# A change to a kernel

A Trainium2 kernel in raw Bass. Each change is traced through the code before it is run; then its result is given, and at the end why.

## The inputs

From the reference program:

~~~python
kernel_name = 'mk_xattn_ffn_d1_seqx_r4_6b7252'
~~~

The reference program's inputs, by name, type and shape:

~~~text
x: float32 [2, 512, 1024]
ctx_4096: float32 [2, 1024, 1024]
L0_xattn_x1_scale: float32 [1]
L0_xattn_x1_zp: float32 [1]
L0_xattn_x2_scale: float32 [1]
L0_xattn_x2_zp: float32 [1]
L0_ffn_gate_w: float32 [8, 1024]
L0_ffn_base_w: float32 [1024, 1024]
L0_ffn_base_b: float32 [1024]
L0_ffn_lora_A: float32 [8, 16, 1024]
L0_ffn_lora_B: float32 [8, 1024, 16]
~~~

## The kernel

This version passes the check below. Parts that the changes do not touch are left out, as marked.

~~~python
from contextlib import ExitStack
import concourse.bass as bass
from concourse import mybir
F32 = mybir.dt.float32
F32R = mybir.dt.float32r
F16 = mybir.dt.float16
I16 = mybir.dt.int16
U16 = mybir.dt.uint16
U8 = mybir.dt.uint8
U32 = mybir.dt.uint32
ALU = mybir.AluOpType
ACT = mybir.ActivationFunctionType
P = 128
HALF = 512
CENTRE = 128.0
QMAX = 255.0
BYTE_ONE = 1024.0
EPS = 1e-5
SCALING = 2.0
RING = 4
QSLOTS = 3
VEC_SCALED = (2, 5)
def xattn_ffn(nc, x, ctx, scales, w_t, ag_t, b_t, base_b, out):
    NB, S, D = x.shape
    S2 = ctx.shape[1]
    TILES = NB * S // P
    TPB = S // P
    KT = D // P
    CT = S2 // P
    AG = ag_t.shape[1] // KT
    ER = b_t.shape[0]
    E = AG - ER
    R = ER // E
    assert ER == P and D == 2 * HALF and CT == KT and TPB == RING and TILES == 2 * TPB
    x_d = x.rearrange("b (t p) d -> (b t) p d", p=P)
    out_d = out.rearrange("b (t p) d -> (b t) p d", p=P)
    ctx_d = ctx.rearrange("b (k p) d -> (b k) p d", p=P)
    w_d = w_t.rearrange("(k p) o -> k p o", p=P)
    place = [(nc.sbuf_base + 63) // 64 * 64]
    def sb(name, shape, dt, at=None):
        size = mybir.dt.size(dt)
        for n in shape[1:]:
            size *= n
        where = place[0] if at is None else at
        if at is None:
            place[0] += (size + 31) // 32 * 32
        return nc.alloc_sbuf_tensor_at(name, shape, dt, offset=where)
    with ExitStack() as stack:
        def psum(name, shape, dt=F32):
            return stack.enter_context(nc.psum_tensor(name, shape, dt))
        def sem(name):
            return stack.enter_context(nc.semaphore(name))
        x_sb = sb("x_sb", [P, TILES, D], F32)
        ring_at = place[0]
        ring = sb("ring", [P, RING, D], F32)
# ... lines 56 to 73 left out
        qx = sb("qx", [P, 2, D], I16)
        c1 = sb("c1", [P, 4, D], F16)
        c1t = sb("c1t", [P, 4, KT, P], F16)
        junk = sb("junk", [P, D], F16)
        zfix = sb("zfix", [P, D], F32)
        csum = sb("csum", [P, D], F16)
        ident_f = sb("ident_f", [P, P], F32)
# ... lines 81 to 99 left out
        qb = sb("qb", [P, TILES], F32)
        rowsum = sb("rowsum", [P, TILES], F32)
        rowfix = sb("rowfix", [P, TILES], F32)
        low_g = sb("low_g", [P, AG], F32)
        top = sb("top", [P, 8], F32)
# ... lines 105 to 109 left out
        assert place[0] <= nc.sbuf_usable_end
        ps_even = [psum(f"ps_even{h}", [P, HALF]) for h in range(2)]
        ps_odd = [psum(f"ps_odd{h}", [P, HALF]) for h in range(2)]
        ps_att = [psum(f"ps_att{h}", [P, HALF]) for h in range(2)]
        ps_t = psum("ps_t", [P, HALF])
        ps_g = psum("ps_g", [P, HALF])
        ffn_bank = [ps_odd, ps_even]
        LAST = TILES - 1
        last_piece = [(ps_even[0], 0, HALF), (ps_even[1], HALF, HALF // 2), (ps_att[0], HALF + HALF // 2, HALF // 2)]
        def att_bank(t):
            return ps_odd if t == 1 else ps_even if t == 2 else ps_att
        def y_bank(t, g):
            return ps_g if (t, g) == (0, 1) else ps_t
        ps_th = ps_t[:, :].bitcast(F16)
        def first_bank(h):
            return (ps_t, ps_odd[0])[h][:, :].bitcast(F16)
        low_t = ps_g[:, HALF - P:HALF]
        x_in = [sem(f"x_in{t}") for t in range(TILES)]
        spare_in = [sem(f"spare_in{k}") for k in range(TPB)]
# ... lines 129 to 134 left out
        consts = sem("consts")
        row_ready = sem("row_ready")
        q_spread = sem("q_spread")
        q_taken = sem("q_taken")
        q_ready = sem("q_ready")
        ss_ready = sem("ss_ready")
        dve_step = sem("dve_step")
        pool_step = sem("pool_step")
        var_ready = [sem(f"var_ready{i}") for i in range(2)]
        rstd_ready = sem("rstd_ready")
        qa_ready = sem("qa_ready")
        qb_ready = sem("qb_ready")
        qx_ready = [sem(f"qx_ready{t}") for t in range(TILES)]
        bytes_ready = sem("bytes_ready")
        c1_ready = sem("c1_ready")
        c1t_psum = sem("c1t_psum")
        c1t_in = {t: sem(f"c1t_in{t}") for t in range(TPB, TILES)}
        c1t_ready = sem("c1t_ready")
        planes_ready = sem("planes_ready")
        planes_in = {t: sem(f"planes_in{t}") for t in range(TPB, TILES)}
        words_ready = sem("words_ready")
        rowsum_ready = sem("rowsum_ready")
        rowfix_ready = sem("rowfix_ready")
        cact_ready = sem("cact_ready")
        cvec_ready = sem("cvec_ready")
        c2_ready = sem("c2_ready")
        csum_ready = sem("csum_ready")
        colsum_psum = sem("colsum_psum")
        zfix_ready = sem("zfix_ready")
        zfix_added = {t: sem(f"zfix_added{t}") for t in range(2, TILES)}
        x1_first = sem("x1_first")
        att_done = sem("att_done")
        att_taken = sem("att_taken")
        y_ready = sem("y_ready")
        bias_added = [sem(f"bias_added{t}") for t in range(TILES)]
        yt_psum = sem("yt_psum")
        yhi_ready = sem("yhi_ready")
        ylo_ready = sem("ylo_ready")
        ag_hi_ready = sem("ag_hi_ready")
        ag_ready = sem("ag_ready")
        whi_ready = sem("whi_ready")
        wlo_ready = sem("wlo_ready")
        bhi_ready = sem("bhi_ready")
        blo_ready = sem("blo_ready")
        ag_done = sem("ag_done")
        top_ready = sem("top_ready")
        ex_ready = sem("ex_ready")
        loww_ready = sem("loww_ready")
        lowt_psum = sem("lowt_psum")
        lthi_ready = sem("lthi_ready")
        ltlo_ready = sem("ltlo_ready")
        ffn_half = sem("ffn_half")
        ffn_done = sem("ffn_done")
        ffn_third = sem("ffn_third")
        out_ready = sem("out_ready")
        ss, ssd1, ssd2, ssdd = (q_ss[:, i:i + 1] for i in range(4))
        act_scaled = [k for k in range(2 * CT) if k not in VEC_SCALED]
        def context_raw(k):
            return x_sb[:, TPB + k, :] if k < TPB else ring[:, k % RING, :]
        def context_landed(eng, k):
            if k < TPB:
                eng.wait_ge(spare_in[k], 16)
            else:
                eng.wait_ge(ring_in[k % RING], 16 * (k // RING))
        def context_scaled(eng, k):
            if k in VEC_SCALED:
                eng.wait_ge(cvec_ready, VEC_SCALED.index(k) + 1)
            else:
                eng.wait_ge(cact_ready, act_scaled.index(k) + 1)
        def low_bytes(t):
            return c1[:, t, :].bitcast(U8).rearrange("p (d two) -> p d two", two=2)[:, :, 0]
        def rows_of(part, t, k):
            return yt[:, t % 2, part, k, :]
        block = stack.enter_context(nc.Block())
        @block.sync
        def _(sp):
            def load_x(t):
                if t >= TPB:
                    context_scaled(sp, t - TPB)
                if t == TPB:
                    for i in range(2, TPB):
                        sp.wait_ge(zfix_added[i], 16)
                sp.dma_start(x_sb[:, t, :], x_d[t]).then_inc(x_in[t], 16)
            def load_context(k):
                if k < TPB:
                    sp.dma_start(context_raw(k), ctx_d[k]).then_inc(spare_in[k], 16)
                    return
                if k >= 2 * RING:
                    context_scaled(sp, k - RING)
                sp.dma_start(context_raw(k), ctx_d[k]).then_inc(ring_in[k % RING], 16)
            def transpose_c1(t):
                sp.wait_ge(c1_ready, t - TPB + 1)
                sp.wait_ge(att_done, 2 * t - 6)
                sp.dma_start(c1t[:, t % 4], c1[:, t % 4, :], transpose=True).then_inc(c1t_in[t], 16)
            def transpose_y(t):
                sp.wait_ge(planes_ready, t - TPB + 1)
                if t > TPB:
                    sp.wait_ge(words_ready, t - TPB)
                for i in range(2):
                    sp.dma_start(yt_planes[:, i], y_planes[:, i, :], transpose=True).then_inc(planes_in[t], 16)
            def load_ag():
                sp.dma_start(ag_raw[:, :], ag_t).then_inc(ag_in, 16)
            def load_w(k):
                sp.dma_start(w_raw[:, k, :], w_d[k]).then_inc(w_in[k], 16)
            def load_b():
                sp.dma_start(b_raw[:, :], b_t).then_inc(b_in, 16)
            def store_last(p):
                _bank, a, n = last_piece[p]
                sp.wait_ge(out_ready, 2 * LAST + p + 1)
                sp.dma_start(out_d[LAST][:, a:a + n], x_sb[:, LAST, a:a + n]).then_inc(stored, 16)
            def store(t, h):
                cols = slice(h * HALF, (h + 1) * HALF)
                sp.wait_ge(out_ready, 2 * t + h + 1)
                sp.dma_start(out_d[t][:, cols], x_sb[:, t, cols]).then_inc(stored, 16)
            load_x(0)
            load_x(1)
# ... lines 251 to 298 left out
        def _(pool):
            steps = [0]
            def chain(ins):
                steps[0] += 1
                ins.then_inc(pool_step, 1)
                pool.wait_ge(pool_step, steps[0])
# ... lines 305 to 313 left out
            def square_constants():
                pool.wait_ge(q_taken, 1)
                chain(pool.tensor_scalar(q_sq[:, 0:1], q_in[:, 0:1], q_in[:, 0:1], 1.0, ALU.mult, ALU.mult))
                chain(pool.tensor_scalar(q_sq[:, 1:2], q_sq[:, 0:1], EPS, 1.0, ALU.mult, ALU.mult))
            def scale_product():
                pool.wait_ge(q_taken, 1)
                chain(pool.tensor_scalar(ss, q_in[:, 0:1], q_in[:, 2:3], 1.0, ALU.mult, ALU.mult))
            def x_scale(t):
                pool.wait_ge(var_ready[0], t + 1)
                chain(pool.tensor_scalar(r_v[:, 0, t:t + 1], mv[:, 0, t, 1:2], q_sq[:, 0:1], q_sq[:, 1:2],
                                         ALU.mult, ALU.add))
                pool.tensor_tensor(qa[:, t:t + 1], r_v[:, 0, t:t + 1], minus_half[:, :],
                                   ALU.pow).then_inc(qa_ready, 1)
            def rstd_x1(t):
                pool.wait_ge(var_ready[1], t + 1)
                chain(pool.tensor_scalar(r_v[:, 1, t:t + 1], mv[:, 1, t, 1:2], EPS, 1.0, ALU.add, ALU.mult))
                pool.tensor_tensor(rstd[:, 1, t:t + 1], r_v[:, 1, t:t + 1], minus_half[:, :],
                                   ALU.pow).then_inc(rstd_ready, 1)
            def quant_constants():
                pool.wait_ge(q_ready, 1)
                chain(pool.tensor_scalar(ssd1, ss, q_d[:, 1:2], 1.0, ALU.mult, ALU.mult))
                chain(pool.tensor_scalar(ssd2, ss, q_d[:, 3:4], 1.0, ALU.mult, ALU.mult))
                pool.tensor_scalar(ssdd, ssd1, q_d[:, 3:4], float(S2), ALU.mult, ALU.mult).then_inc(ss_ready, 1)
            def add_zfix(t):
                pool.wait_ge(zfix_ready, 2 * (t // TPB) + 2)
                pool.wait_ge(qx_ready[t], 1)
                pool.dma_start(x_sb[:, t, :], zfix[:, :], accum_op=ALU.add).then_inc(zfix_added[t], 16)
            def add_bias(t):
                pool.wait_ge(y_ready, t + 1)
                if t == 0:
                    pool.wait_ge(w_in[KT - 1], 16)
                pool.dma_start(x_sb[:, t, :], base_b.rearrange("(a d) -> a d", a=1).broadcast_to([P, D]),
                               accum_op=ALU.add).then_inc(bias_added[t], 16)
            square_constants()
            x_scale(0)
# ... lines 349 to 353 left out
            rstd_x1(0)
            add_zfix(2)
            add_zfix(3)
            rstd_x1(1)
            add_bias(0)
# ... lines 359 to 363 left out
            rstd_x1(3)
            add_zfix(4)
            add_zfix(5)
            x_scale(6)
            x_scale(7)
            add_bias(3)
            rstd_x1(4)
            rstd_x1(5)
            add_zfix(7)
            add_zfix(6)
            rstd_x1(6)
            add_bias(6)
            rstd_x1(7)
            add_bias(5)
            add_bias(7)
            add_bias(4)
        @block.scalar
        def _(act):
            def scale_context(k):
                act.wait_ge(q_ready, 1)
                context_landed(act, k)
                if k >= QSLOTS:
                    act.wait_ge(c2_ready, k - QSLOTS + 1)
                act.activation(qc[:, k % QSLOTS, :], context_raw(k), ACT.Relu, bias=q_in[:, 3:4],
                               scale=q_rec[:, 2:3]).then_inc(cact_ready, 1)
            def scale_x(t):
                act.wait_ge(qb_ready, t + 1)
                if t < TPB:
                    act.wait_ge(bytes_ready, t + 1)
                    to = low_bytes(t)
                else:
                    if t >= TPB + 2:
                        act.wait_ge(c1_ready, t - TPB - 1)
                    to = qx[:, t % 2, :]
                act.activation(to, x_sb[:, t, :], ACT.Relu, bias=qb[:, t:t + 1],
                               scale=qa[:, t:t + 1]).then_inc(qx_ready[t], 1)
            def take_c1t(t):
                act.wait_ge(c1t_psum, t + 2)
                act.activation(c1t[:, t].rearrange("p k m -> p (k m)"), ps_th, ACT.Copy,
                               bias=-(BYTE_ONE + CENTRE)).then_inc(c1t_ready, 1)
            def zero_point_row(t):
                if t < TPB:
                    act.wait_ge(qx_ready[t], 1 if t else 2)
                else:
                    act.wait_ge(c1_ready, t - TPB + 1)
                act.activation(junk[:, :], c1[:, t % 4, :], ACT.Copy, bias=-(BYTE_ONE + CENTRE) if t < TPB else 0.0,
                               accum_out=rowsum[:, t:t + 1]).then_inc(rowsum_ready, 1)
                if t == 0:
                    act.wait_ge(ss_ready, 1)
                act.wait_ge(rowsum_ready, t + 1)
                act.mul(rowfix[:, t:t + 1], rowsum[:, t:t + 1], ssd2).then_inc(rowfix_ready, 1)
            def zero_point_columns(b):
                act.wait_ge(colsum_psum, b + 1)
                if b == 0:
                    act.wait_ge(ss_ready, 1)
                else:
                    act.wait_ge(x1_first, 2)
                    for t in range(2, TPB):
                        act.wait_ge(zfix_added[t], 16)
                for h in range(2):
                    act.activation(zfix[:, h * HALF:(h + 1) * HALF], ps_even[h][:, :], ACT.Identity, bias=ssdd,
                                   scale=ssd1).then_inc(zfix_ready, 1)
            def split_w_hi(k):
                act.wait_ge(w_in[k], 16)
                act.activation(w_hi[:, k, :], w_raw[:, k, :], ACT.Copy).then_inc(whi_ready, 1)
            def split_b_hi():
                act.wait_ge(b_in, 16)
                act.activation(b_hi[:, :], b_raw[:, :], ACT.Copy).then_inc(bhi_ready, 1)
            def split_ag_hi():
                act.wait_ge(ag_in, 16)
                act.activation(ag[:, :, 0, :], ag_raw[:, :].rearrange("p (k n) -> p k n", k=KT),
                               ACT.Copy).then_inc(ag_hi_ready, 1)
            def halve_y(t):
                act.wait_ge(y_ready, t + 1)
                if t > TPB:
                    act.wait_ge(planes_in[t - 1], 32)
                halves = y[:, :].bitcast(U16).rearrange("p (d two) -> p d two", two=2)
                for i in range(2):
                    ins = act.activation(y_planes[:, i, :], halves[:, :, i], ACT.Copy)
                ins.then_inc(planes_ready, 1)
            def join_y(t):
                act.wait_ge(planes_in[t], 32)
                if t > TPB:
                    act.wait_ge(ylo_ready, 2 * t)
                halves = y_words[:, :].bitcast(U16).rearrange("p (d two) -> p d two", two=2)
                for i in range(2):
                    ins = act.activation(halves[:, :, i], yt_planes[:, i].rearrange("p k m -> p (k m)"), ACT.Copy)
                ins.then_inc(words_ready, 1)
            def split_words_hi(t):
                act.wait_ge(words_ready, t - TPB + 1)
                act.wait_ge(ffn_done, t - 1)
                act.activation(yt[:, t % 2, 0].rearrange("p k m -> p (k m)"), y_words[:, :],
                               ACT.Copy).then_inc(yhi_ready, 2)
            def split_y_hi(t, g):
                act.wait_ge(yt_psum, 2 * t + g + 1)
                if t >= 2:
                    act.wait_ge(ffn_done, t - 1)
                if t == 1:
                    act.wait_ge(ag_ready, 1)
                act.activation(yt[:, t % 2, 0, 4 * g:4 * g + 4, :].rearrange("p k m -> p (k m)"), y_bank(t, g)[:, :],
                               ACT.Copy).then_inc(yhi_ready, 1)
            def exp_gate(t):
                act.wait_ge(top_ready, t + 1)
                act.activation(ex[:, :], top[:, 0:1], ACT.Exp, bias=top[:, 1:2], scale=-1.0).then_inc(ex_ready, 1)
            def split_low_hi(t):
                act.wait_ge(lowt_psum, t + 1)
                if t >= 1:
                    act.wait_ge(ffn_done, t)
                act.activation(lt_hi[:, :], low_t, ACT.Copy).then_inc(lthi_ready, 1)
            act.dma_start(q_one[:, :], scales.rearrange("(a b) -> a b", a=1)).then_inc(q_loaded, 16)
            act.preload_act_table_set("natural_log_exp_and_others")
            act.wait_ge(consts, 1)
            scale_context(0)
            scale_context(1)
            scale_x(1)
            take_c1t(1)
            scale_context(3)
            scale_context(4)
            scale_x(2)
            scale_context(6)
            scale_context(7)
            take_c1t(2)
            zero_point_columns(0)
            scale_x(3)
            split_w_hi(0)
            take_c1t(3)
            split_w_hi(1)
            split_w_hi(2)
            split_y_hi(0, 0)
            split_w_hi(3)
            split_y_hi(0, 1)
            split_ag_hi()
            split_w_hi(4)
            scale_context(8)
            split_w_hi(5)
            split_w_hi(6)
            split_y_hi(1, 0)
            split_w_hi(7)
            split_y_hi(1, 1)
            zero_point_row(0)
            exp_gate(0)
            scale_x(4)
            zero_point_row(1)
            scale_context(9)
            split_b_hi()
            scale_context(10)
            split_low_hi(0)
            scale_context(11)
            exp_gate(1)
            scale_context(12)
            split_y_hi(2, 0)
            scale_context(13)
            scale_context(14)
            split_low_hi(1)
            scale_context(15)
            split_y_hi(2, 1)
            scale_x(5)
# ... lines 521 to 543 left out
            join_y(6)
            split_words_hi(6)
            halve_y(7)
            split_low_hi(5)
            join_y(7)
            exp_gate(6)
            split_words_hi(7)
            split_low_hi(6)
            zero_point_row(6)
            zero_point_row(7)
            exp_gate(7)
            split_low_hi(7)
        @block.vector
        def _(dve):
            steps = [0]
            def chain(ins):
                steps[0] += 1
                ins.then_inc(dve_step, 1)
                dve.wait_ge(dve_step, steps[0])
            def row_of_ones():
                dve.memset(one_row[:, :], 1.0).then_inc(row_ready, 1)
            def take_scales():
                dve.wait_ge(q_spread, 1)
                dve.tensor_copy(q_in[:, :], ps_t[:, 0:4]).then_inc(q_taken, 1)
            def quant_reciprocals():
                dve.wait_ge(q_taken, 1)
                chain(dve.reciprocal(q_rec[:, :], q_in[:, :]))
                dve.tensor_scalar(q_d[:, :], q_in[:, :], -1.0, CENTRE, ALU.mult, ALU.add).then_inc(q_ready, 1)
            def variance(ln, t):
                if ln == 0:
                    dve.wait_ge(x_in[t], 16)
                elif t < 2:
                    dve.wait_ge(x1_first, t + 1)
                else:
                    dve.wait_ge(att_taken, 2 * t + 2)
                dve.bn_stats(stats[:, ln, t, 0, :], x_sb[:, t, 0:HALF]).then_inc(dve_step, 1)
                steps[0] += 1
                chain(dve.bn_stats(stats[:, ln, t, 1, :], x_sb[:, t, HALF:D]))
                dve.bn_aggr(mv[:, ln, t, :], stats[:, ln, t, :, :].rearrange("p a b -> p (a b)")).then_inc(var_ready[ln], 1)
            def x_shift(t):
                dve.wait_ge(qa_ready, t + 1)
                dve.scalar_tensor_tensor(out=qb[:, t:t + 1], in0=mv[:, 0, t, 0:1], scalar=qa[:, t:t + 1],
                                         in1=q_in[:, 1:2], op0=ALU.mult, op1=ALU.subtract,
                                         reverse1=True).then_inc(qb_ready, 1)
            def byte_ones(t):
                dve.memset(c1[:, t, :], BYTE_ONE).then_inc(bytes_ready, 1)
            def quantise_first(h):
                dve.wait_ge(qb_ready, 1)
                dve.wait_ge(bytes_ready, 1)
                cols = slice(h * HALF, (h + 1) * HALF)
                dve.tensor_scalar(low_bytes(0)[:, cols], x_sb[:, 0, cols], qa[:, 0:1], qb[:, 0:1],
                                  ALU.mult, ALU.add).then_inc(qx_ready[0], 1)
            def take_first(h):
                dve.wait_ge(c1t_psum, h + 1)
                dve.tensor_scalar(c1t[:, 0, 4 * h:4 * h + 4].rearrange("p k m -> p (k m)"), first_bank(h)[:, 0:HALF],
                                  -(BYTE_ONE + CENTRE), 1.0, ALU.add, ALU.mult).then_inc(c1t_ready, 1)
            def cut_x(t):
                dve.wait_ge(qx_ready[t], 1)
                dve.wait_ge(c1t_psum, t - 2)
                dve.wait_ge(rowsum_ready, t - 3)
                dve.tensor_scalar(c1[:, t % 4, :], qx[:, t % 2, :], QMAX, -CENTRE,
                                  ALU.min, ALU.add).then_inc(c1_ready, 1)
            def scale_context(k):
                dve.wait_ge(q_ready, 1)
                context_landed(dve, k)
                if k >= QSLOTS:
                    dve.wait_ge(c2_ready, k - QSLOTS + 1)
                dve.tensor_scalar(qc[:, k % QSLOTS, :], context_raw(k), q_rec[:, 2:3], q_in[:, 3:4],
                                   ALU.mult, ALU.add).then_inc(cvec_ready, 1)
            def cut_context(k):
                context_scaled(dve, k)
                if k >= CT:
                    dve.wait_ge(att_done, 2 * TPB)
                    dve.wait_ge(colsum_psum, 1)
                dve.tensor_scalar(c2[:, k % CT, :], qc[:, k % QSLOTS, :], QMAX, -CENTRE,
                                  ALU.min, ALU.add).then_inc(c2_ready, 1)
            def add_attention(t):
                if t == 0:
                    dve.wait_ge(ss_ready, 1)
                elif t > 1:
                    dve.wait_ge(zfix_added[t], 16)
                for h in range(2):
                    dve.wait_ge(att_done, 2 * t + h + 1)
                    cols = slice(h * HALF, (h + 1) * HALF)
                    dve.scalar_tensor_tensor(out=x_sb[:, t, cols], in0=att_bank(t)[h][:, :], scalar=ss,
                                             in1=x_sb[:, t, cols], op0=ALU.mult, op1=ALU.add).then_inc(att_taken, 1)
            def add_zfix(t):
                dve.wait_ge(zfix_ready, 2)
                dve.wait_ge(att_taken, 2 * t + 2)
                dve.tensor_tensor(x_sb[:, t, :], x_sb[:, t, :], zfix[:, :], ALU.add).then_inc(x1_first, 1)
            def sum_context(k):
                a = c2[:, 0, :] if k == 1 else csum[:, :]
                if k > 1:
                    dve.wait_ge(csum_ready, k - 1)
                dve.wait_ge(c2_ready, CT + k + 1)
                dve.tensor_tensor(csum[:, :], a, c2[:, k, :], ALU.add).then_inc(csum_ready, 1)
            def normalise_x1(t):
                dve.wait_ge(rstd_ready, t + 1)
                if t > TPB:
                    dve.wait_ge(planes_ready, t - TPB)
                elif t >= 1:
                    dve.wait_ge(yt_psum, 2 * t)
                dve.tensor_scalar(y[:, :], x_sb[:, t, :], mv[:, 1, t, 0:1], rstd[:, 1, t:t + 1],
                                  ALU.subtract, ALU.mult).then_inc(y_ready, 1)
            def split_y_lo(t, g):
                dve.wait_ge(yhi_ready, 2 * t + g + 1)
                ks = slice(4 * g, 4 * g + 4)
                dve.tensor_tensor(yt[:, t % 2, 1, ks, :].rearrange("p k m -> p (k m)"), y_bank(t, g)[:, :],
                                  yt[:, t % 2, 0, ks, :].rearrange("p k m -> p (k m)").bitcast(F32),
                                  ALU.subtract).then_inc(ylo_ready, 1)
            def split_words_lo(t):
                dve.wait_ge(yhi_ready, 2 * t + 2)
                dve.tensor_tensor(yt[:, t % 2, 1].rearrange("p k m -> p (k m)"), y_words[:, :],
                                  yt[:, t % 2, 0].rearrange("p k m -> p (k m)").bitcast(F32),
                                  ALU.subtract).then_inc(ylo_ready, 2)
            def split_w_lo(k):
                dve.wait_ge(whi_ready, k + 1)
                dve.tensor_tensor(w_lo[:, k, :], w_raw[:, k, :], w_hi[:, k, :].bitcast(F32),
                                  ALU.subtract).then_inc(wlo_ready, 1)
            def split_b_lo():
                dve.wait_ge(bhi_ready, 1)
                dve.tensor_tensor(b_lo[:, :], b_raw[:, :], b_hi[:, :].bitcast(F32),
                                  ALU.subtract).then_inc(blo_ready, 1)
            def split_ag_lo():
                dve.wait_ge(ag_hi_ready, 1)
                dve.tensor_tensor(ag[:, :, 1, :], ag_raw[:, :].rearrange("p (k n) -> p k n", k=KT),
                                  ag[:, :, 0, :].bitcast(F32), ALU.subtract).then_inc(ag_ready, 1)
            def top_logits(t):
                dve.wait_ge(ag_done, t + 1)
                if t >= 1:
                    dve.wait_ge(loww_ready, t)
                chain(dve.tensor_copy(low_g[:, :], ps_g[:, 0:AG]))
                chain(dve.tensor_tensor(low_g[:, :], low_g[:, :], ps_g[:, AG:2 * AG], ALU.add))
                dve.max(top[:, :], low_g[:, ER:AG]).then_inc(top_ready, 1)
            def weigh_low(t):
                dve.wait_ge(top_ready, t + 1)
                chain(dve.max_index(top_i[:, :], top[:, :], low_g[:, ER:AG]))
                dve.wait_ge(ex_ready, t + 1)
                chain(dve.tensor_scalar(den[:, :], ex[:, :], 1.0, 1.0 / SCALING, ALU.add, ALU.mult))
                dve.reciprocal(w0[:, :], den[:, :]).then_inc(dve_step, 1)
                steps[0] += 1
                chain(dve.scalar_tensor_tensor(out=hot[:, 0, :], in0=iota[:, :], scalar=top_i[:, 1:2],
                                               in1=ex[:, :].broadcast_to([P, E]), op0=ALU.is_equal, op1=ALU.mult))
                chain(dve.scalar_tensor_tensor(out=hot[:, 1, :], in0=iota[:, :], scalar=top_i[:, 0:1],
                                               in1=hot[:, 0, :], op0=ALU.is_equal, op1=ALU.add))
                if t >= 1:
                    dve.wait_ge(lowt_psum, t)
                dve.scalar_tensor_tensor(out=low_w[:, :].rearrange("p (e r) -> p e r", e=E),
                                         in0=low_g[:, 0:ER].rearrange("p (e r) -> p e r", e=E), scalar=w0[:, :],
                                         in1=hot[:, 1, :].unsqueeze(2).broadcast_to([P, E, R]),
                                         op0=ALU.mult, op1=ALU.mult).then_inc(loww_ready, 1)
            def split_low_lo(t):
                dve.wait_ge(lthi_ready, t + 1)
                dve.tensor_tensor(lt_lo[:, :], low_t, lt_hi[:, :].bitcast(F32), ALU.subtract).then_inc(ltlo_ready, 1)
            def finish_last(p):
                bank, a, n = last_piece[p]
                if p == 0:
                    dve.wait_ge(bias_added[LAST], 16)
                    dve.wait_ge(rowfix_ready, TILES)
                    dve.wait_ge(ffn_half, TILES)
                elif p == 1:
                    dve.wait_ge(ffn_third, 1)
                else:
                    dve.wait_ge(ffn_done, TILES)
                dve.scalar_tensor_tensor(out=x_sb[:, LAST, a:a + n], in0=bank[:, 0:n],
                                         scalar=rowfix[:, LAST:LAST + 1], in1=x_sb[:, LAST, a:a + n],
                                         op0=ALU.add, op1=ALU.add).then_inc(out_ready, 1)
            def finish_tile(t):
                dve.wait_ge(bias_added[t], 16)
                dve.wait_ge(rowfix_ready, t + 1)
                for h in range(2):
                    dve.wait_ge(ffn_done if h else ffn_half, t + 1)
                    cols = slice(h * HALF, (h + 1) * HALF)
                    dve.scalar_tensor_tensor(out=x_sb[:, t, cols], in0=ffn_bank[t % 2][h][:, :],
                                             scalar=rowfix[:, t:t + 1], in1=x_sb[:, t, cols],
                                             op0=ALU.add, op1=ALU.add).then_inc(out_ready, 1)
            row_of_ones()
            for k in range(0, 3):
                byte_ones(k)
            take_scales()
            byte_ones(3)
            quant_reciprocals()
            variance(0, 0)
            variance(0, 1)
            x_shift(0)
            cut_context(0)
            quantise_first(0)
            quantise_first(1)
            x_shift(1)
            cut_context(1)
            take_first(0)
            scale_context(2)
            take_first(1)
            cut_context(2)
            variance(0, 2)
            cut_context(3)
            x_shift(2)
            cut_context(4)
            scale_context(5)
            for k in range(5, 8):
                cut_context(k)
            variance(0, 3)
            add_attention(0)
            x_shift(3)
            add_zfix(0)
            variance(1, 0)
            split_w_lo(0)
            normalise_x1(0)
            add_attention(1)
            split_y_lo(0, 0)
            add_zfix(1)
            split_y_lo(0, 1)
            variance(1, 1)
            split_ag_lo()
            normalise_x1(1)
            split_w_lo(1)
            add_attention(2)
            split_y_lo(1, 0)
            variance(1, 2)
            top_logits(0)
            variance(0, 4)
            split_w_lo(2)
            split_w_lo(3)
            x_shift(4)
            split_y_lo(1, 1)
            weigh_low(0)
            cut_x(4)
            add_attention(3)
            split_w_lo(4)
            split_w_lo(5)
            normalise_x1(2)
            cut_context(8)
            cut_context(9)
            top_logits(1)
            split_w_lo(6)
            split_w_lo(7)
            split_b_lo()
            split_low_lo(0)
            cut_context(10)
            weigh_low(1)
            cut_context(11)
            cut_context(12)
# ... lines 786 to 855 left out
        def _(pe):
            t_bank_free = [None]
            def wait_t_bank():
                if t_bank_free[0] is not None:
                    pe.wait_ge(*t_bank_free[0])
            def spread_scales():
                pe.wait_ge(q_loaded, 16)
                pe.wait_ge(row_ready, 1)
                pe.matmul(ps_t[:, 0:4], one_row[:, :], q_one[:, :], start=True, stop=True).then_inc(q_spread, 1)
            def warm_up(n):
                for _i in range(n):
                    pe.matmul(ps_g[:, :], ones[:, :], ones[:, :].unsqueeze(1).broadcast_to([P, HALF // P, P]),
                              start=True, stop=True)
            def keep_warm():
                pe.wait_ge(var_ready[0], 1)
                for _i in range(3):
                    pe.matmul(ps_g[:, :], ones[:, :], ones[:, :].unsqueeze(1).broadcast_to([P, HALF // P, P]),
                              start=True, stop=True)
            def transpose_first(h):
                pe.wait_ge(qx_ready[0], h + 1)
                for k in range(4):
                    ins = pe.transpose(first_bank(h)[:, k * P:(k + 1) * P], c1[:, 0, (4 * h + k) * P:(4 * h + k + 1) * P],
                                       ident_h[:, :])
                ins.then_inc(c1t_psum, 1)
                if h == 0:
                    t_bank_free[0] = (c1t_ready, 1)
            def transpose_c1(t):
                wait_t_bank()
                pe.wait_ge(qx_ready[t], 1)
                for k in range(KT):
                    ins = pe.transpose(ps_th[:, k * P:(k + 1) * P], c1[:, t % 4, k * P:(k + 1) * P], ident_h[:, :])
                ins.then_inc(c1t_psum, 1)
                t_bank_free[0] = (c1t_ready, t + 2)
            def transpose_y(t, g):
                if y_bank(t, g) is ps_t:
                    wait_t_bank()
                pe.wait_ge(y_ready, t + 1)
                for k in range(4 * g, 4 * g + 4):
                    ins = pe.transpose(y_bank(t, g)[:, (k % 4) * P:(k % 4 + 1) * P], y[:, k * P:(k + 1) * P], ident_f[:, :])
                ins.then_inc(yt_psum, 1)
                if y_bank(t, g) is ps_t:
                    t_bank_free[0] = (ylo_ready, 2 * t + g + 1)
            def attention(t, k, h):
                pe.wait_ge(c2_ready, CT * (t // TPB) + k + 1)
                if t == 0 and k in (0, 4):
                    pe.wait_ge(c1t_ready, k // 4 + 1)
                if k == 0:
                    if 0 < t < TPB:
                        pe.wait_ge(c1t_ready, t + 2)
                    elif t >= TPB:
                        pe.wait_ge(c1t_in[t], 16)
                    if t == 2:
                        pe.wait_ge(zfix_ready, 2)
                    if t == 3:
                        pe.wait_ge(att_taken, 2)
                    if t >= TPB:
                        pe.wait_ge(att_taken, 2 * t)
                ins = pe.matmul(att_bank(t)[h][:, :], c1t[:, t % 4, k, :], c2[:, k, h * HALF:(h + 1) * HALF],
                                start=(k == 0), stop=(k == CT - 1))
                if k == CT - 1:
                    ins.then_inc(att_done, 1)
            def column_sums_first(k):
                pe.wait_ge(c2_ready, k + 1)
                for h in range(2):
                    ins = pe.matmul(ps_even[h][:, :], ones[:, :], c2[:, k, h * HALF:(h + 1) * HALF],
                                    start=(k == 0), stop=(k == CT - 1))
                if k == CT - 1:
                    ins.then_inc(colsum_psum, 1)
            def column_sums_second():
                pe.wait_ge(csum_ready, CT - 1)
                pe.wait_ge(out_ready, 4)
                for h in range(2):
                    ins = pe.matmul(ps_even[h][:, :], ones[:, :], csum[:, h * HALF:(h + 1) * HALF],
                                    start=True, stop=True)
                ins.then_inc(colsum_psum, 1)
            def low_and_gate(t, k):
                if k == 0:
                    if t == 0:
                        pe.wait_ge(ag_ready, 1)
                        pe.wait_ge(ylo_ready, 2)
                    elif t == 1:
                        pe.wait_ge(top_ready, 1)
                    else:
                        pe.wait_ge(ltlo_ready, t)
                if k % 4 == 0:
# ... lines 941 to 950 left out
            def bank_free(t):
                if t == 0:
                    pe.wait_ge(att_taken, 4)
                elif t == 1:
                    pe.wait_ge(att_taken, 6)
                else:
                    pe.wait_ge(out_ready, 2 * (t - 1))
                    if t == 3:
                        pe.wait_ge(zfix_ready, 4)
            def one_pass(t, k, part, w, start):
                for h in range(2):
                    pe.matmul(ffn_bank[t % 2][h][:, :], rows_of(part, t, k), w[:, k, h * HALF:(h + 1) * HALF],
                              start=start, stop=False)
            def base_high(t, k):
                if k == 0:
                    bank_free(t)
                if k % 4 == 0:
                    pe.wait_ge(ylo_ready, 2 * t + k // 4 + 1)
                pe.wait_ge(whi_ready, k + 1)
                one_pass(t, k, 0, w_hi, k == 0)
                one_pass(t, k, 1, w_hi, False)
            def base_low(t, k):
                pe.wait_ge(wlo_ready, k + 1)
                one_pass(t, k, 0, w_lo, False)
            def base(t, k):
                if k == 0:
                    bank_free(t)
                if k % 4 == 0:
                    pe.wait_ge(ylo_ready, 2 * t + k // 4 + 1)
                one_pass(t, k, 0, w_hi, k == 0)
                one_pass(t, k, 0, w_lo, False)
                one_pass(t, k, 1, w_hi, False)
            def base_last(p, k):
                bank, a, n = last_piece[p]
                if k == 0:
                    pe.wait_ge(out_ready, 2 * (LAST - 1))
                    if p == 2:
                        pe.wait_ge(att_taken, 2 * TILES)
                if k % 4 == 0:
                    pe.wait_ge(ylo_ready, 2 * LAST + k // 4 + 1)
                pe.matmul(bank[:, 0:n], rows_of(0, LAST, k), w_hi[:, k, a:a + n], start=(k == 0), stop=False)
                pe.matmul(bank[:, 0:n], rows_of(0, LAST, k), w_lo[:, k, a:a + n], start=False, stop=False)
                pe.matmul(bank[:, 0:n], rows_of(1, LAST, k), w_hi[:, k, a:a + n], start=False, stop=False)
            def lora_last(p):
                bank, a, n = last_piece[p]
                pe.wait_ge(ltlo_ready, TILES)
                pe.matmul(bank[:, 0:n], lt_hi[:, :], b_hi[:, a:a + n], start=False, stop=False)
                pe.matmul(bank[:, 0:n], lt_hi[:, :], b_lo[:, a:a + n], start=False, stop=False)
                ins = pe.matmul(bank[:, 0:n], lt_lo[:, :], b_hi[:, a:a + n], start=False, stop=True)
                ins.then_inc((ffn_half, ffn_third, ffn_done)[p], 1)
            def transpose_low(t):
                pe.wait_ge(loww_ready, t + 1)
                if t == 0:
                    pe.wait_ge(top_ready, 2)
                else:
                    pe.wait_ge(ltlo_ready, t)
                pe.transpose(low_t, low_w[:, :], ident_f[:, :]).then_inc(lowt_psum, 1)
            def lora(t, h):
                if h == 0:
                    pe.wait_ge(ltlo_ready, t + 1)
                    if t == 0:
                        pe.wait_ge(blo_ready, 1)
                cols = slice(h * HALF, (h + 1) * HALF)
                bank = ffn_bank[t % 2][h][:, :]
                pe.matmul(bank, lt_hi[:, :], b_hi[:, cols], start=False, stop=False)
                pe.matmul(bank, lt_hi[:, :], b_lo[:, cols], start=False, stop=False)
                ins = pe.matmul(bank, lt_lo[:, :], b_hi[:, cols], start=False, stop=True)
                ins.then_inc(ffn_done if h else ffn_half, 1)
            pe.wait_ge(consts, 4)
# ... lines 1020 to 1330 left out
_SCALES = ("L0_xattn_x1_scale", "L0_xattn_x1_zp", "L0_xattn_x2_scale", "L0_xattn_x2_zp")
def kernel(**inputs):
    import numpy as _np
    import concourse.bacc as _bacc
    from concourse import mybir as _mybir
    from concourse.bass_utils import run_bass_kernel_spmd as _run
    x = _np.ascontiguousarray(inputs["x"])
    d = x.shape[-1]
# ... lines 1339 to 1350 left out
    aps = {name: nc.dram_tensor(name, a.shape, _mybir.dt.from_np(a.dtype), kind="ExternalInput").ap()
           for name, a in laid.items()}
    out = nc.dram_tensor("out_x", x.shape, _mybir.dt.float32, kind="ExternalOutput").ap()
    xattn_ffn(nc, aps["in_x"], aps["in_ctx"], aps["in_scales"], aps["in_w_t"], aps["in_ag_t"],
              aps["in_b_t"], aps["in_base_b"], out)
    r = _run(nc, [laid], core_ids=[0])
    return r.results[0]["out_x"]
~~~

## The check

Each version is built for the chip and then run in the instruction-level simulator with its race detector on. The run must end, and the outputs must be finite and agree with the reference within bounds. A version can fail by a data race, a semaphore race, a deadlock, NaN or inf, wrong values, a read of memory that it has not written, or a refusal by the build. The simulator fills memory that was never written with NaN and refuses most reads of bytes that still belong to an earlier tile.

## Change 1, to the kernel above

~~~diff
--- before.py
+++ after.py
@@ -1,3 +1,4 @@
+import struct
 from contextlib import ExitStack
 import concourse.bass as bass
 from concourse import mybir
@@ -15,6 +16,7 @@
 CENTRE = 128.0
 QMAX = 255.0
 BYTE_ONE = 1024.0
+TWO_ONES = struct.unpack("<f", struct.pack("<HH", 0x6400, 0x6400))[0]
 EPS = 1e-5
 SCALING = 2.0
 RING = 4
@@ -163,6 +165,7 @@
         zfix_ready = sem("zfix_ready")
         zfix_added = {t: sem(f"zfix_added{t}") for t in range(2, TILES)}
         x1_first = sem("x1_first")
+        columns_taken = sem("columns_taken")
         att_done = sem("att_done")
         att_taken = sem("att_taken")
         y_ready = sem("y_ready")
@@ -397,10 +400,6 @@
                     to = qx[:, t % 2, :]
                 act.activation(to, x_sb[:, t, :], ACT.Relu, bias=qb[:, t:t + 1],
                                scale=qa[:, t:t + 1]).then_inc(qx_ready[t], 1)
-            def take_c1t(t):
-                act.wait_ge(c1t_psum, t + 2)
-                act.activation(c1t[:, t].rearrange("p k m -> p (k m)"), ps_th, ACT.Copy,
-                               bias=-(BYTE_ONE + CENTRE)).then_inc(c1t_ready, 1)
             def zero_point_row(t):
                 if t < TPB:
                     act.wait_ge(qx_ready[t], 1 if t else 2)
@@ -411,13 +410,17 @@
                 if t == 0:
                     act.wait_ge(ss_ready, 1)
                 act.wait_ge(rowsum_ready, t + 1)
+                if t == 0:
+                    act.activation(rowfix[:, t:t + 1], rowsum[:, t:t + 1], ACT.Identity, bias=ssdd,
+                                   scale=ssd2).then_inc(rowfix_ready, 1)
+                    return
                 act.mul(rowfix[:, t:t + 1], rowsum[:, t:t + 1], ssd2).then_inc(rowfix_ready, 1)
             def zero_point_columns(b):
                 act.wait_ge(colsum_psum, b + 1)
                 if b == 0:
                     act.wait_ge(ss_ready, 1)
                 else:
-                    act.wait_ge(x1_first, 2)
+                    act.wait_ge(x1_first, 1)
                     for t in range(2, TPB):
                         act.wait_ge(zfix_added[t], 16)
                 for h in range(2):
@@ -476,17 +479,14 @@
             scale_context(0)
             scale_context(1)
             scale_x(1)
-            take_c1t(1)
             scale_context(3)
             scale_context(4)
             scale_x(2)
             scale_context(6)
             scale_context(7)
-            take_c1t(2)
             zero_point_columns(0)
             scale_x(3)
             split_w_hi(0)
-            take_c1t(3)
             split_w_hi(1)
             split_w_hi(2)
             split_y_hi(0, 0)
@@ -572,8 +572,11 @@
             def variance(ln, t):
                 if ln == 0:
                     dve.wait_ge(x_in[t], 16)
-                elif t < 2:
-                    dve.wait_ge(x1_first, t + 1)
+                elif t == 0:
+                    dve.wait_ge(att_taken, 2)
+                    dve.wait_ge(columns_taken, 2)
+                elif t == 1:
+                    dve.wait_ge(x1_first, 1)
                 else:
                     dve.wait_ge(att_taken, 2 * t + 2)
                 dve.bn_stats(stats[:, ln, t, 0, :], x_sb[:, t, 0:HALF]).then_inc(dve_step, 1)
@@ -586,7 +589,7 @@
                                          in1=q_in[:, 1:2], op0=ALU.mult, op1=ALU.subtract,
                                          reverse1=True).then_inc(qb_ready, 1)
             def byte_ones(t):
-                dve.memset(c1[:, t, :], BYTE_ONE).then_inc(bytes_ready, 1)
+                dve.memset(c1[:, t, :].bitcast(F32), TWO_ONES).then_inc(bytes_ready, 1)
             def quantise_first(h):
                 dve.wait_ge(qb_ready, 1)
                 dve.wait_ge(bytes_ready, 1)
@@ -596,6 +599,10 @@
             def take_first(h):
                 dve.wait_ge(c1t_psum, h + 1)
                 dve.tensor_scalar(c1t[:, 0, 4 * h:4 * h + 4].rearrange("p k m -> p (k m)"), first_bank(h)[:, 0:HALF],
+                                  -(BYTE_ONE + CENTRE), 1.0, ALU.add, ALU.mult).then_inc(c1t_ready, 1)
+            def take_c1t(t):
+                dve.wait_ge(c1t_psum, t + 2)
+                dve.tensor_scalar(c1t[:, t].rearrange("p k m -> p (k m)"), ps_th,
                                   -(BYTE_ONE + CENTRE), 1.0, ALU.add, ALU.mult).then_inc(c1t_ready, 1)
             def cut_x(t):
                 dve.wait_ge(qx_ready[t], 1)
@@ -619,7 +626,7 @@
                                   ALU.min, ALU.add).then_inc(c2_ready, 1)
             def add_attention(t):
                 if t == 0:
-                    dve.wait_ge(ss_ready, 1)
+                    dve.wait_ge(columns_taken, 2)
                 elif t > 1:
                     dve.wait_ge(zfix_added[t], 16)
                 for h in range(2):
@@ -627,10 +634,18 @@
                     cols = slice(h * HALF, (h + 1) * HALF)
                     dve.scalar_tensor_tensor(out=x_sb[:, t, cols], in0=att_bank(t)[h][:, :], scalar=ss,
                                              in1=x_sb[:, t, cols], op0=ALU.mult, op1=ALU.add).then_inc(att_taken, 1)
-            def add_zfix(t):
+            def add_columns():
+                dve.wait_ge(colsum_psum, 1)
+                dve.wait_ge(ss_ready, 1)
+                dve.wait_ge(qx_ready[0], 2)
+                for h in range(2):
+                    cols = slice(h * HALF, (h + 1) * HALF)
+                    dve.scalar_tensor_tensor(out=x_sb[:, 0, cols], in0=ps_even[h][:, :], scalar=ssd1,
+                                             in1=x_sb[:, 0, cols], op0=ALU.mult, op1=ALU.add).then_inc(columns_taken, 1)
+            def add_zfix():
                 dve.wait_ge(zfix_ready, 2)
-                dve.wait_ge(att_taken, 2 * t + 2)
-                dve.tensor_tensor(x_sb[:, t, :], x_sb[:, t, :], zfix[:, :], ALU.add).then_inc(x1_first, 1)
+                dve.wait_ge(att_taken, 4)
+                dve.tensor_tensor(x_sb[:, 1, :], x_sb[:, 1, :], zfix[:, :], ALU.add).then_inc(x1_first, 1)
             def sum_context(k):
                 a = c2[:, 0, :] if k == 1 else csum[:, :]
                 if k > 1:
@@ -736,6 +751,7 @@
             take_first(1)
             cut_context(2)
             variance(0, 2)
+            take_c1t(1)
             cut_context(3)
             x_shift(2)
             cut_context(4)
@@ -743,15 +759,17 @@
             for k in range(5, 8):
                 cut_context(k)
             variance(0, 3)
+            add_columns()
+            take_c1t(2)
             add_attention(0)
             x_shift(3)
-            add_zfix(0)
             variance(1, 0)
             split_w_lo(0)
             normalise_x1(0)
+            take_c1t(3)
             add_attention(1)
             split_y_lo(0, 0)
-            add_zfix(1)
+            add_zfix()
             split_y_lo(0, 1)
             variance(1, 1)
             split_ag_lo()
@@ -906,6 +924,7 @@
                         pe.wait_ge(c1t_in[t], 16)
                     if t == 2:
                         pe.wait_ge(zfix_ready, 2)
+                        pe.wait_ge(columns_taken, 2)
                     if t == 3:
                         pe.wait_ge(att_taken, 2)
                     if t >= TPB:
~~~

### Trace

1. Hunks in order.
- `TWO_ONES`: the fp32 whose bits are 0x64006400.
- New semaphore `columns_taken`.
- ACT `take_c1t` is removed, with its `c1t_psum` wait and `c1t_ready` increment.
- `zero_point_row(0)`: `rowfix[:,0]` gains bias `ssdd`.
- `zero_point_columns(1)`: the `x1_first` wait goes from 2 to 1.
- The ACT order loses `take_c1t(1..3)`.
- `variance(1,0)` waits `att_taken` 2 and `columns_taken` 2; `variance(1,1)` waits `x1_first` 1.
- `byte_ones` writes `c1` through an F32 view.
- DVE gains `take_c1t`: `ps_th` (bank `ps_t`) into `c1t[:, t]`.
- `add_attention(0)` waits `columns_taken` 2 instead of `ss_ready`.
- New `add_columns`: a DVE read of `ps_even[h]` added into `x_sb[:,0]`. `add_zfix` serves tile 1 only.
- DVE order: three `take_c1t` calls and `add_columns` inserted, `add_zfix(0)` removed.
- PE `attention(2,0,h)` also waits `columns_taken` 2.

2. Memset value. Is 0x6400 equal to 1024.0 in fp16? The exponent field is 25, so the value is 2^10 = 1024. The fp32 0x64006400 is a normal number with exponent field 200 and survives the Python float exactly. The row offset is t·2048 bytes and `sb` aligns to 32 bytes, so the F32 view starts aligned. The bytes match the old memset.

3. Arithmetic. Previously tile 0 received `ssd1·colsum + ssdd` before the second layer norm. Now it receives `ssd1·colsum` from `add_columns`, and `ssdd` arrives in `rowfix` at `finish_tile(0)`. The term `ssdd` is constant along a row, so `(x − mean)·rstd` is unchanged by leaving it out. The residual gets it back through `scalar=rowfix[:, 0:1]`. `ssdd` is written by `quant_constants` with `ss_ready`, and ACT waits `ss_ready` 1 before the Identity. The sums agree up to rounding.

4. `x1_first` count. There is now one increment, from `add_zfix()`. Both waiters ask for 1. `zero_point_columns(1)` overwrites `zfix` after its only DVE reader has finished, and the Pool readers stay guarded by `zfix_added[2]` and `zfix_added[3]`. The count matches.

5. `x_sb[:,0]` accesses.
- `add_columns` writes it after `qx_ready[0]` reaches 2, so both `quantise_first` reads are done.
- The `bn_stats` reads of `variance(0,0)` are chained, and `qx_ready[0]` follows from them through `qa_ready` and `qb_ready`.
- `add_attention(0)` waits `columns_taken` 2 before its read-modify-write. That wait also carries `ss_ready`, since `add_columns` waited for it.
- `variance(1,0)` waits `att_taken` 2.

Each same-engine dependency has a semaphore.

6. `c1t_ready` order. All increments now come from DVE: `take_first(0)` gives 1, `take_first(1)` gives 2, and `take_c1t(1..3)` give 3, 4, 5. The PE waits `t + 2` map to exactly one producer each. DVE reads one PSUM input as F16 with an SBUF output, the same form as `take_first`. The bank `ps_t` is rewritten only after `wait_t_bank()` on `(c1t_ready, t + 2)`, which now fires when the DVE read completes.

7. Removed ACT waits. ACT no longer waits `c1t_psum` 3, 4, 5. Does a later ACT access lean on them? `zero_point_row(t)` only reads `c1`, alongside PE reads of SBUF. `scale_x(4)` writes `qx`, not `c1`. `split_y_hi(0,0)` reads `ps_t` after `yt_psum` 1, which follows a `transpose_y` that passed `wait_t_bank`. Nothing printed depended on the dropped waits.

8. Deadlock from the moved copies. The PE call order (lines 1020 to 1330) is left out.
- `take_c1t(1)` stands before `cut_context(3)` and needs `c1t_psum` 3, so PE must issue `transpose_c1(1)` before any matmul that waits `c2_ready` 4. In the passing version ACT ran `take_c1t(1)` before `scale_context(3)`, which `cut_context(3)` needs, so the constraint already held.
- `take_c1t(2)` follows `add_columns` and needs `c1t_psum` 4. Formerly it preceded `zero_point_columns(0)` on ACT and followed `scale_context(7)`. Now `c1t_ready` 4 also needs `colsum_psum` 1. A cycle arises only if PE waits `c1t_ready` 4 before `column_sums_first(7)`. The waiter `transpose_c1(3)` needs `scale_x(3)`, which follows `zero_point_columns(0)`, so it already came after the column sums. `attention(2,0)` waits `zfix_ready` 2, also after them.
- `take_c1t(3)` follows `normalise_x1(0)` and precedes `add_attention(1)`. It needs `transpose_c1(3)` before any PE wait on `att_taken` 4 or `ylo_ready`. On ACT it formerly preceded `split_y_hi(0,0)`, which `split_y_lo(0,0)` needs, so the `ylo_ready` side held. Whether PE waits `att_taken` 4 earlier cannot be read from printed lines: `bank_free(0)` comes with `ylo_ready` 1 in `base_high(0,0)`, which already implies the later position.

No cycle shows in the printed lines.

9. Writers of `ps_even`. `column_sums_first` finishes with `colsum_psum` 1, which `add_columns` waits for. The next writer, `attention(2,0,h)` through `att_bank(2) = ps_even`, waits both `zfix_ready` 2 and `columns_taken` 2. The write side is ordered in both directions.

10. Readers of `ps_even`. Two engines now read the column sums.
- ACT `zero_point_columns(0)` waits `colsum_psum` 1 and `ss_ready` 1, then reads `ps_even[0]` and `ps_even[1]`.
- DVE `add_columns` waits `colsum_psum` 1, `ss_ready` 1 and `qx_ready[0]` 2, then reads the same two banks over all 128 partitions.

Does any edge order DVE after ACT? The last ACT-fed wait before `add_columns` is `cut_context(7)` on `cact_ready` from `scale_context(7)`, which precedes `zero_point_columns(0)` on ACT. `variance(0,3)` waits only `x_in[3]`. `add_columns` has no `zfix_ready` wait, and `colsum_psum` comes from PE after `c2_ready` 8, before either read.

Does any edge order ACT after DVE? `zero_point_columns(0)` has no `columns_taken` wait, and with `take_c1t(2)` gone it directly follows `scale_context(7)`. The ACT wait on `qb_ready` 4 in `scale_x(3)` comes after it.

So both engines are released by the same increment and both start on `ps_even[0]`. The Trainium skill, "PSUM — Partial Sum Buffer", states that two engines on one bank and quadrant at once raise a collision error, a ScalarE read against a VectorE read included, and that colliding readers mostly get wrong data. In the old code DVE read `zfix` in SBUF after `zfix_ready` 2, so ACT was the sole reader of these banks. The change opens an unordered ACT read against a DVE read of both banks.

11. Does `zfix` still get read for batch 0? Yes, by `add_zfix()` and the Pool `add_zfix(2)` and `add_zfix(3)`, so the ACT read of `ps_even` is live. SBUF and PSUM use is unchanged, and only one semaphore is added.

12. Weighing. The values, counts and write-side ordering close, and no deadlock appears in the printed lines, though the PE order is unseen. The missing order in step 10 is absent on every schedule, since no semaphore path links the two PSUM reads. It is met early, right after `colsum_psum` reaches 1. The remaining doubt is whether the detector counts a read against a read in one bank; the check names PSUM bank conflicts among its races. The forecast is a bank conflict on `ps_even` between `zero_point_columns(0)` and `add_columns`.

Verdict before the run: it fails with a data race (chance of passing: 22 in 100).

### Result

The version failed with a data race.

~~~text
PsumBankConflict: PSUM bank conflict (core 0): DVE READ(ps_even0) and the earlier Activation READ(ps_even0) both use PSUM bank 0, partitions 0-31, and nothing orders them: the earlier instruction is Activation instruction #10 and engine DVE is only synchronized with Activation instructions through #9.
Prior Instruction I-382 : ACT Activation wait:S[ss_ready]>=1 out=[dt.float32@zfix_70_set:[[1024, 128], [1, 512]]] in=[dt.float32@ps_even0_set:[[512, 128], [1, 512]], dt.float32@q_ss_84_set+3:[[4, 128], [1, 1]], dt.float32@q_ss_84_set+1:[[4, 128], [1, 1]], 0] func=ActivationFunctionType.Identity  update:S[zfix_ready]++1
Current Instruction I-668 : DVE TensorScalarPtr wait:S[qx_ready0]>=2 out=[dt.float32@x_sb_49_set:[[8192, 128], [1, 512]]] in=[dt.float32@ps_even0_set:[[512, 128], [1, 512]], dt.float32@q_ss_84_set+1:[[4, 128], [1, 1]], dt.float32@x_sb_49_set:[[8192, 128], [1, 512]]] op0=AluOpType.mult reverse0=False op1=AluOpType.add reverse1=False apply_transpose=False is_tensor_scalar_addr=False is_scalar_tensor_tensor=True is_tensor_tensor_scan=False negate_second_output=False  update:S[columns_taken]++1
~~~

## Trying a fix

Step 10 found this: Activation instruction #10 (I-382, `zero_point_columns(0)`) and DVE I-668 (`add_columns`) both read `ps_even0`, with DVE synchronized only through #9. The repair must order both bank pairs; `zfix_ready` already counts the ACT reads, so `add_columns` can wait for it per half.

~~~diff
--- before.py
+++ after.py
@@ -640,4 +640,5 @@
                 dve.wait_ge(qx_ready[0], 2)
                 for h in range(2):
+                    dve.wait_ge(zfix_ready, h + 1)
                     cols = slice(h * HALF, (h + 1) * HALF)
                     dve.scalar_tensor_tensor(out=x_sb[:, 0, cols], in0=ps_even[h][:, :], scalar=ssd1,
~~~

Each DVE read of `ps_even[h]` now follows completion of the ACT read of the same bank; ACT may still read `ps_even[1]` while DVE reads `ps_even[0]`, which are different banks. The waits close no printed cycle, because `zero_point_columns(0)` needs only DVE work placed before `add_columns`. Later ACT increments follow the counted ones in order. The remaining risk is the left-out PE order, where the moved `take_c1t` calls could hide a second fault. Chance of passing: 86 in 100.

The patched version passed the check.

The run confirms that the per-half wait orders the two readers, and that the moved copies end in the simulator with outputs within bounds; the patched version was not run on a chip. The patch cures the fault. It gives up DVE reading a bank of column sums before ACT has finished with it. `columns_taken` 2 now implies `zfix_ready` 2, so the separate `zfix_ready` wait in `attention(2, 0, h)` is likely spare, though untested.

## Why change 1 failed

The rule comes from the Trainium skill, "PSUM — Partial Sum Buffer": two engines may not use one bank and quadrant at once, reads against reads included.

Before the change DVE never read the column sums in PSUM: it took `zfix` from SBUF after `zfix_ready` 2. Its read of `ps_even` in `add_attention(2)` followed `att_done` from matmuls that waited on `zfix_ready` 2.

On a chip the fault is met when the two reads overlap: that page reports status 1004 and mostly wrong data for colliding readers.

The trace in hindsight. Step 10 decided it, by the right cause and the right pair.

One claim in step 10 is false: "ACT was the sole reader of these banks". DVE already read `ps_even` in `add_attention(2)`, `finish_tile` for odd `t` and `finish_last`. ACT was sole reader only of the column sums.

Step 8 and step 9's "next writer" rested on the left-out PE order. The patched version keeps the moved `take_c1t` calls and runs to the end in the simulator, which settles step 8's deadlock doubt there, and its outputs bear out step 3's arithmetic. The message settles step 12's doubt: read against read in one bank is counted. Step 12's support for it, "the check names PSUM bank conflicts among its races", is false: the check as printed names a data race and a semaphore race, not bank conflicts. The trace named no second fault, and the patched version's pass shows none.

To carry over. When a change lets a second engine access a PSUM bank and quadrant that another engine already uses, even if both only read, a shared wait on the producer's semaphore does not order the two. Check, for each bank and quadrant that both touch, that a chain of semaphore waits leads from the completion of one access to the start of the other, in either direction.
